# A change to a kernel

A Trainium2 kernel in raw Bass. Each change is traced through the code before it is run; then its result is given, and at the end why.

## The inputs

From the reference program:

~~~python
kernel_name = 'mk_adaln_ffn_d2_seqx_r4_3d198b'
~~~

The reference program's inputs, by name, type and shape:

~~~text
x: float32 [32, 64, 1024]
cond_128: float32 [32, 128]
fside_S_0: float32 [64]
L0_cond_W0: float32 [128, 128]
L0_cond_b0: float32 [128]
L0_cond_W1: float32 [128, 128]
L0_cond_b1: float32 [128]
L0_cond_W2: float32 [128, 8]
L0_cond_b2: float32 [8]
L0_cond_weight: float32 [8, 64, 64, 1]
L0_cond_bias_k: float32 [8, 64]
L0_ffn_weight: float32 [1024, 1024]
L0_ffn_bias: float32 [1024]
L0_ffn_gate_w: float32 [8, 1024]
L0_ffn_in_channel_scale: float32 [8, 1024]
L0_ffn_out_channel_scale: float32 [8, 1024]
L1_cond_weight: float32 [64, 16, 9]
L1_cond_c_weight: float32 [64, 128]
L1_ffn_W: float32 [1024, 1024]
L1_ffn_b: float32 [1024]
L1_ffn_Wq: float32 [256, 1024]
L1_ffn_Wk: float32 [256, 1024]
L1_ffn_A: float32 [8, 16, 1024]
L1_ffn_Bm: float32 [8, 1024, 16]
~~~

## The kernel

This version passes the check below. Parts that the changes do not touch are left out, as marked.

~~~python
from contextlib import ExitStack
import concourse.bass as bass
from concourse import mybir
F32 = mybir.dt.float32
F32R = mybir.dt.float32r
ALU = mybir.AluOpType
ACT = mybir.ActivationFunctionType
AX = mybir.AxisListType
P = 128
B, S, H = 32, 64, 1024
TILES = B * S // P
PAIRS = TILES // 2
L8 = H // P
HALF = 512
E = 8
K8 = 8
R = 16
DK = 32
GROUPS, CG, TAPS = 4, 16, 9
NBG = 2 * GROUPS
NB = P + 1
NQK = 2 * E * DK
NA = E * R
NH = (NQK + NA) // 2
NW = 2 * NH + HALF
EP = 32
C_W0, C_CT, C_B0, C_B1 = 0, 128, 160, 161
C_W1, C_W2, C_CW = 162, 290, 298
C_GATE, C_ID, C_SEL = 362, 618, 746
C_RLO, C_SLO, C_SSG = 754, 755, 756
C_END = 757
PRODUCTS = ((0, 0), (0, 1), (1, 0))
TURN_AT, BLOCK_AT, SUM_AT, CONV0_AT = 7, 18, 26, 8
SIGNS_FIRST = 4
LORA_AT = 11
R_B2, R_FS, R_BK = 0, 8, 72
R_HALF, R_TILE, R_END = 136, 264, 392
def adaln_ffn_kernel(nc, x, consts, rows, mix, wsign, scales, bias0, toep, wearly, wlate, bm, bias1, out):
    x1_dram = nc.dram_tensor("x1_scratch", (TILES * P, H), F32, kind="Internal").ap()
    rows_dram = nc.dram_tensor("token_rows_scratch", (2, B, S), F32, kind="Internal").ap()
    aggb_row = rows_dram[0:1].rearrange("a b s -> a (b s)")
    ctx_row = rows_dram[1:2].rearrange("a b s -> a (b s)")
    ctx = ExitStack()
    with ctx:
        def sb(name, shape, dt=F32):
            return ctx.enter_context(nc.sbuf_tensor(name, shape, dt))
        def sem(name):
            return ctx.enter_context(nc.semaphore(name))
        def sems(name):
            return [sem(f"{name}{p}") for p in range(2)]
        cst = sb("cst", [P, C_END])
        rws = sb("rws", [64, R_END])
        late = sb("late", [P, 2 * L8 * HALF], F32R)
        early = sb("early", [P, 2, L8, NW], F32R)
        lora = sb("lora", [P, 2, H], F32R)
        band = sb("band", [P, 2 * GROUPS, P])
        late_raw = sb("late_raw", [P, 2, H])
        stage = sb("stage", [P, 2, NW])
        scale_w = sb("scale_w", [P, HALF], F32R)
        parts = sb("parts", [P, 2, 2, L8, P], F32R)
        y_t = sb("y_t", [P, 2, L8, P])
        work = sb("work", [P, 3, H])
        xs = sb("xs", [P, 2, H])
        raw = sb("raw", [P, 2, NBG, NB])
        mix_w = sb("mix_w", [P, S, K8])
        weighted = sb("weighted", [P, S, K8])
        agg = sb("agg", [P, 2, S])
        att_bc = sb("att_bc", [P, TILES, K8])
        bias_bc = sb("bias_bc", [P, H])
        row_bc = sb("row_bc", [P, 2, P])
        routing = sb("routing", [P, P])
        routing_hi = sb("routing_hi", [P, P], F32R)
# ... lines 73 to 78 left out
        hid = sb("hid", [P, 2, B])
        att = sb("att", [B, 64])
        att_t = sb("att_t", [K8, B])
        tok_rows = sb("tok_rows", [B, 2, S])
        signs = late[:, :].rearrange("p (c n) -> p c n", c=L8)
        wlate_s = late[:, :].rearrange("p (a c n) -> p a c n", a=2, c=L8)
        z_t = y_t[:, 0, :, :]
        os_sb = work[:, 0, :]
        resid = work[:, 1:3, :]
        sign_src = [stage[:, 0, 0:H], stage[:, 1, 0:H], late_raw[:, 0, :], late_raw[:, 1, :], os_sb,
                    band[:, :, :].rearrange("p a n -> p (a n)"), resid[:, 0, :], resid[:, 1, :]]
        att_tiles = wh[0:B, :].rearrange("b (t k) -> b t k", t=TILES)
        att_rep = qk[0:K8, :, :].rearrange("k a n -> k (a n)").rearrange("k (b r) -> k b r", b=4)
        late_src = [late_raw[:, 0, :], late_raw[:, 1, :], stage[:, 1, 0:H], xs[:, 0, :]]
        ident = cst[:, C_ID:C_ID + P]
        bank = [ctx.enter_context(nc.psum_tensor(f"bank{k}", [P, HALF], F32)) for k in range(8)]
        consts_loaded = [sem(f"consts_loaded{k}") for k in range(3)]
        rows_loaded = sem("rows_loaded")
        mix_loaded = sem("mix_loaded")
        scales_loaded = sem("scales_loaded")
        bias0_loaded = sem("bias0_loaded")
        bias1_loaded = sem("bias1_loaded")
        x_loaded = sems("x_loaded")
        x_again_loaded = sems("x_again_loaded")
        aggb_loaded = sems("aggb_loaded")
        ctx_loaded = sems("ctx_loaded")
        stage_loaded = sems("stage_loaded")
        stage_hi = sems("stage_hi")
        stage_lo = sems("stage_lo")
# ... lines 108 to 110 left out
        ctx_done = sem("ctx_done")
        att_step = sem("att_step")
        att_exp = sem("att_exp")
        att_turned = sem("att_turned")
        att_t_ready = sem("att_t_ready")
        aggb_done = sem("aggb_done")
        tok_rows_ready = sem("tok_rows_ready")
        att_rep_ready = sem("att_rep_ready")
        att_tiled = sem("att_tiled")
        att_spread = sem("att_spread")
        att_bc_ready = sem("att_bc_ready")
        first_rows_done = sem("first_rows_done")
        first_rows_ready = sem("first_rows_ready")
        sign_loaded = [sem(f"sign_loaded{c}") for c in range(L8)]
        signs_ready = sem("signs_ready")
        agg_weighted = sem("agg_weighted")
        agg_ready = sem("agg_ready")
# ... lines 128 to 181 left out
        def tile_rows(dram, t):
            return dram[bass.ds(t * P, P), :]
        @block.sync
        def _(sp):
            def load_x(i, p):
                sp.dma_start(xs[:, p, :], tile_rows(x, 2 * i + p)).then_inc(x_loaded[p], 16)
            def load_row(row, i, p, loaded):
                src = row[0:1, bass.ds((2 * i + p) * P, P)]
                sp.dma_start(row_bc[:, p, :], src.broadcast_to([P, P])).then_inc(loaded[p], 16)
            def load_stage(p, src, n):
                sp.dma_start(stage[:, p, 0:n], src).then_inc(stage_loaded[p], 16)
            def load_consts(k, lo, hi):
                sp.dma_start(cst[:, lo:hi], consts[:, lo:hi]).then_inc(consts_loaded[k], 16)
            def load_sign(c):
                sp.dma_start(sign_src[c], wsign[:, c, :]).then_inc(sign_loaded[c], 16)
            load_consts(0, C_W0, C_W1)
            sp.dma_start(rws[:, :], rows).then_inc(rows_loaded, 16)
            load_consts(2, C_GATE, C_END)
            load_x(0, 0)
            for c in range(3):
                load_sign(c)
            sp.dma_start(bias_bc[:, 0:HALF], scales).then_inc(scales_loaded, 16)
            load_sign(3)
            load_x(0, 1)
            for c in range(4, L8):
                load_sign(c)
            sp.wait_ge(tok_rows_ready, 2)
            sp.dma_start(rows_dram.rearrange("a b s -> b a s"), tok_rows[:, :, :]).then_inc(rows_stored, 16)
            def load_next(i, p, biased):
                sp.wait_ge(y_biased, biased)
                load_x(i, p)
                load_row(aggb_row, i, p, aggb_loaded)
            def load_again(i, p):
                sp.dma_start(resid[:, p, :], tile_rows(x, 2 * i + p)).then_inc(x_again_loaded[p], 16)
            sp.wait_ge(rows_stored, 16)
            load_next(1, 0, 2)
            for p in range(2):
                sp.wait_ge(signs_ready, 7 + p)
                load_again(0, p)
            sp.wait_ge(scale_ready, 1)
            sp.dma_start(bias_bc[:, :], bias0.broadcast_to([P, H])).then_inc(bias0_loaded, 16)
            load_next(1, 1, 4)
            late_pairs = wlate.rearrange("q (k c) n -> k q (c n)", c=2)
# ... lines 225 to 230 left out
            def store_x1(i, p):
                sp.wait_ge(x1_ready, 4 * i + 2 * p + 2)
                sp.dma_start(tile_rows(x1_dram, 2 * i + p), resid[:, p, :]).then_inc(x1_stored[p], 16)
            def replace_x1(i, p):
                store_x1(i, p)
                sp.wait_ge(x1_stored[p], 16 * (i + 1))
                load_again(i + 1, p)
            def next_chunk(i):
                sp.wait_ge(stage_hi[0], i + 1)
                sp.wait_ge(stage_lo[0], i + 1)
                load_stage(0, wearly[:, bass.ds(i + 1, 1), :].rearrange("p a n -> p (a n)"), NW)
# ... lines 242 to 254 left out
            sp.dma_start(stage[:, 1, 0:H], late_pairs[2]).then_inc(late_loaded[2], 16)
            sp.wait_ge(y_done, 2 * TILES - 2)
            sp.dma_start(xs[:, 0, :], late_pairs[3]).then_inc(late_loaded[3], 16)
            for p in range(2):
# ... lines 259 to 262 left out
            def load_raw(i, p):
                sp.wait_ge(x1_stored[p], 16 * (i + 1))
                src = tile_rows(x1_dram, 2 * i + p).rearrange("(n c) (l q) -> l c n q", c=CG, l=L8)
                half = L8 // 2
                for lo in range(2):
                    for l in range(half):
                        part = (lo * half + l) * CG
                        at = 1 - lo
                        sp.dma_start(raw[part:part + CG, p, :, at:at + P],
                                     src[(1 - lo) * half + l]).then_inc(raw_loaded[p], 16)
# ... lines 273 to 275 left out
            replace_x1(last - 1, 1)
            sp.wait_ge(xb_ready, 2 * TILES)
            sp.dma_start(bias_bc[:, :], bias1.broadcast_to([P, H])).then_inc(bias1_loaded, 16)
            store_x1(last, 0)
            store_x1(last, 1)
            def load_resid(i, p):
                sp.dma_start(resid[:, p, :], tile_rows(x1_dram, 2 * i + p)).then_inc(resid_loaded[p], 16)
# ... lines 283 to 285 left out
            def store_out(i, p, both):
                sp.wait_ge(out_ready, both)
                sp.dma_start(tile_rows(out, 2 * i + p), resid[:, p, :]).then_inc(out_stored[p], 16)
# ... lines 289 to 295 left out
                    sp.wait_ge(out_stored[p], 16 * (i + 1))
                    load_resid(i + 1, p)
            store_out(last, 0, 4 * last + 2)
            for h in range(2):
                sp.wait_ge(out_ready, 4 * last + 3 + h)
                cols = slice(h * HALF, (h + 1) * HALF)
                sp.dma_start(tile_rows(out, TILES - 1)[:, cols], resid[:, 1, cols]).then_inc(out_stored[1], 16)
            for p in range(2):
                sp.wait_ge(out_stored[p], 16 * (PAIRS + p))
        @block.tensor
        def _(pe):
            mm = nc.tensor.matmul
            pe.wait_ge(consts_loaded[0], 16)
            mm(bank[0][:, 0:B], cst[:, C_W0:C_W0 + P], cst[:, C_CT:C_CT + B], start=True, stop=True).then_inc(mlp_done, 1)
            pe.wait_ge(consts_loaded[1], 16)
            pe.wait_ge(mlp_act, 1)
            mm(bank[0][:, B:2 * B], cst[:, C_W1:C_W1 + P], hid[:, 0, :], start=True, stop=True).then_inc(mlp_done, 1)
            pe.wait_ge(mlp_act, 2)
            mm(bank[2][0:B, 0:K8], hid[:, 1, :], cst[:, C_W2:C_W2 + K8], start=True, stop=True).then_inc(mlp_done, 1)
            mm(bank[7][0:B, 0:S], cst[:, C_CT:C_CT + B], cst[:, C_CW:C_CW + S], start=True, stop=True).then_inc(ctx_done, 1)
            pe.wait_ge(consts_loaded[2], 16)
            pe.wait_ge(att_tiled, 1)
            mm(bank[2][:, 0:P], rws[0:B, R_HALF:R_HALF + P], wh[0:B, :], start=True, stop=True).then_inc(att_spread, 1)
            nc.tensor.transpose(bank[3][0:K8, 0:B], att[:, 32:32 + K8], ident[0:B, 0:B]).then_inc(att_turned, 1)
            bias_k = rws[0:K8, R_BK:R_BK + S]
            pe.wait_ge(att_t_ready, 1)
            mm(bank[5][0:B, 0:S], att_t[:, :], bias_k, start=True, stop=True).then_inc(aggb_done, 1)
            pe.wait_ge(att_rep_ready, 1)
            for b in range(4):
                last = mm(bank[4][:, b * S:(b + 1) * S], att_rep[:, b, :], bias_k, start=True, stop=True)
            last.then_inc(first_rows_done, 1)
            def inputs_of_y(i, p):
                pe.wait_ge(x_loaded[p], 16 * (i + 1))
                pe.wait_ge(agg_ready, 2 * i + p + 1)
            def product_y(i, p):
                for c in range(L8):
                    for b in range(2):
                        for g in range(2):
                            at = c * P + g * S
                            rows = slice(b * S, (b + 1) * S)
                            made = mm(bank[b][g * S:(g + 1) * S, c * S:(c + 1) * S], xs[rows, p, at:at + S],
                                      agg[rows, p, :], start=True, stop=True)
                        if c == L8 - 1:
                            made.then_inc(y_done, 1)
            def product_logits(i, p, first_tile=False):
                pe.wait_ge(y_biased, 4 * i + 2 * p + 2)
                if not first_tile:
                    pe.wait_ge(gate_exp, 2 * i + p)
                for c in range(L8):
                    at = slice(EP * (c % 4), EP * (c % 4) + EP)
                    made = mm(bank[2][at, 0:P], cst[:, C_GATE + c * EP:C_GATE + (c + 1) * EP], y_t[:, p, c, :],
                              start=(c < 4), stop=(c >= 4))
                made.then_inc(logits_made, 1)
            def sum_logits(i, p, first_tile=False):
                pe.wait_ge(logits_copied, 2 * i + p + 1)
                if not first_tile:
                    pe.wait_ge(u_ready, 4 * i + 2 * p - 1)
                mm(bank[2][:, 0:E], logits_t[:, :], cst[:, C_SEL:C_SEL + E], start=True, stop=True).then_inc(logits_done, 1)
            def turn_routing(i, p, first_tile=False):
                pe.wait_ge(routing_ready, 2 * i + p + 1)
                if not first_tile:
                    pe.wait_ge(u_ready, 4 * i + 2 * p)
                nc.tensor.transpose(bank[3][:, 0:P], routing[:, :], ident).then_inc(routing_turned, 1)
            def product_scales(i, p, first_tile=False, copied=1):
                pe.wait_ge(routing_split, 2 * i + p + 1)
                pe.wait_ge(logits_copied, 2 * i + p + copied)
                if not first_tile:
                    pe.wait_ge(out_scale_ready, 4 * i + 2 * p)
                for c in range(4):
                    for h in range(2):
                        rows = slice(32 * h, 32 * h + 32)
                        made = mm(bank[2 + h][:, c * P:(c + 1) * P], scale_w[rows, c * P:(c + 1) * P],
                                  routing_t[rows, :], start=True, stop=True)
                        if c == 3:
                            made.then_inc(in_scale_done, 1)
                    if c < 2:
                        rows = slice(64 + 32 * c, 96 + 32 * c)
                        mm(bank[6 + c][:, :], routing_t[rows, :], scale_w[rows, :], start=True,
                           stop=True).then_inc(out_scale_done, 1)
            def ffn0_step(i, p, k, first_tile=False):
                h, c, a = k // 16, k % 16 // 8 * 4 + k % 4, k % 8 // 4
                if k in (0, 8):
                    pe.wait_ge(u_hi, 4 * i + 2 * p + 1 + k // 8)
                if k in (4, 12):
                    pe.wait_ge(u_lo, 4 * i + 2 * p + 1 + k // 8)
                if k % 16 == 0 and not first_tile:
                    pe.wait_ge(scaled, 4 * i + 2 * p - 1 + h)
                if first_tile and h == 0 and a == 0:
                    pe.wait_ge(signs_ready, c + 1)
                last = mm(bank[4 + h][:, :], parts[:, p, a, c, :], signs[:, c, h * HALF:(h + 1) * HALF],
                          start=(k % 16 == 0), stop=(k % 16 == 15))
                if k % 16 == 15:
                    last.then_inc(ffn0_done, 1)
            inputs_of_y(0, 0)
            product_y(0, 0)
            inputs_of_y(0, 1)
            product_logits(0, 0, True)
            product_y(0, 1)
            sum_logits(0, 0, True)
            turn_routing(0, 0, True)
            pe.wait_ge(scale_ready, 1)
            product_scales(0, 0, True)
            def period0(i, p, one, two=None, three=None):
                for k in range(32):
                    if k == TURN_AT:
                        turn_routing(*one)
                    if k == BLOCK_AT:
                        if three:
                            inputs_of_y(*three)
                        if two:
                            product_logits(*two)
                        if three:
                            product_y(*three)
                        product_scales(*one, copied=2 if two else 1)
                    if k == SUM_AT and two:
                        sum_logits(*two)
                    ffn0_step(i, p, k)
            for k in range(32):
                if k == 6:
                    pe.wait_ge(u_ready, 1)
                    product_logits(0, 1)
                if k == 10:
                    inputs_of_y(1, 0)
                    sum_logits(0, 1)
                    product_y(1, 0)
                if k == 16:
                    turn_routing(0, 1)
                if k == 22:
                    inputs_of_y(1, 1)
                    product_logits(1, 0)
                    product_y(1, 1)
                    product_scales(0, 1, copied=2)
                if k == 28:
                    sum_logits(1, 0)
                ffn0_step(0, 0, k, True)
            period0(0, 1, (1, 0), (1, 1), (2, 0))
            with pe.Fori(1, PAIRS - 2) as i:
# ... lines 433 to 438 left out
            def inputs_of_conv(i, p):
                pe.wait_ge(raw_loaded[p], (i + 1) * (16 * L8))
            def product_conv(p, other):
                low, high = slice(0, S), slice(S, P)
                steps = ((low, 1, slice(0, P)), (high, 0, slice(0, P)), (low, 0, low), (high, 1, high))
                for n in range(NBG):
                    for k, (rows, s, cols) in enumerate(steps):
                        into = (bank[n // 4], bank[other + n // 4])[k % 2]
                        at = (n % 4) * P
# ... lines 448 to 453 left out
            for k in range(32):
                if k == CONV0_AT:
                    pe.wait_ge(y_biased, 2 * TILES)
                    pe.wait_ge(band_loaded, 16)
                    pe.wait_ge(pads_zeroed, 2)
                    pe.wait_ge(u_ready, 2 * TILES)
                    inputs_of_conv(0, 0)
                    product_conv(0, 2)
                ffn0_step(last_i, 1, k)
            def z_step(dst, w, p, k, close=True):
                c, (a, b) = k // 3, PRODUCTS[k % 3]
                return mm(dst, parts[:, p, a, c, :], w(b, c), start=(k == 0), stop=(close and k == 23))
            def period1(i, p, ni, q, late_ready=None):
                pe.wait_ge(z_hi, 4 * i + 2 * p + 2)
                pe.wait_ge(z_lo, 4 * i + 2 * p + 2)
                for h in range(2):
                    for k in range(24):
                        if h == 1 and k == 12 and ni is not None:
                            inputs_of_conv(ni, q)
                            if late_ready:
                                pe.wait_ge(out_scale_ready, 2 * TILES)
                            else:
                                pe.wait_ge(out_ready, 4 * i + 2 * p)
# ... lines 477 to 480 left out
                if late_ready:
                    pe.wait_ge(scaled, 2 * TILES)
                o = [bank[4 + 2 * p], bank[5 + 2 * p]]
                for k in range(24):
# ... lines 485 to 490 left out
                def add_lora(h):
                    for k, (a, b) in enumerate(PRODUCTS):
                        last = mm(o[h][:, :], wh_t[:, a, :], lora[:, b, h * HALF:(h + 1) * HALF],
                                  start=False, stop=(k == 2))
                    last.then_inc(ffn1_done, 1)
# ... lines 496 to 506 left out
            pe.wait_ge(z_biased, 2)
            pe.wait_ge(u_ready, 2 * TILES)
            period1(0, 0, 0, 1, True)
            def gates(i, p):
                pe.wait_ge(qk_mult, 2 * i + p)
                pe.wait_ge(z_biased, 4 * i + 2 * p + 2)
# ... lines 513 to 516 left out
                    gates(i, p)
                    pe.wait_ge(out_ready, 4 * i + 2 * p - 2)
                    period1(i, p, i + p, 1 - p)
            gates(last_i, 0)
            pe.wait_ge(out_ready, 4 * last_i - 2)
            period1(last_i, 0, last_i, 1)
            gates(last_i, 1)
            pe.wait_ge(out_ready, 4 * last_i)
            period1(last_i, 1, None, None)
        @block.scalar
        def _(act):
            do = nc.scalar.activation
            act.dma_start(cst[:, C_W1:C_GATE], consts[:, C_W1:C_GATE]).then_inc(consts_loaded[1], 16)
            act.dma_start(mix_w[:, :, :], mix).then_inc(mix_loaded, 16)
            for k in range(2):
                act.wait_ge(mlp_done, k + 1)
                do(hid[:, k, :], bank[0][:, k * B:(k + 1) * B], ACT.Gelu,
                   bias=cst[:, C_B0 + k:C_B0 + k + 1]).then_inc(mlp_act, 1)
            act.wait_ge(att_step, 2)
            do(att[:, 16:16 + K8], att[:, 0:K8], ACT.Exp, bias=att[:, 8:9], accum_out=att[:, 9:10]).then_inc(att_exp, 1)
            act.wait_ge(att_turned, 1)
            do(att_t[:, :], bank[3][0:K8, 0:B], ACT.Copy).then_inc(att_t_ready, 1)
            do(att_rep[:, :, :], bank[3][0:K8, 0:4].rearrange("k (b a) -> k b a", a=1).broadcast_to([K8, 4, P]),
               ACT.Copy).then_inc(att_rep_ready, 1)
            act.wait_ge(first_rows_done, 1)
            do(row_bc[:, :, :].rearrange("p a n -> p (a n)"), bank[4][:, 0:2 * P], ACT.Copy).then_inc(first_rows_ready, 1)
            def take_signs(c):
                act.wait_ge(sign_loaded[c], 16)
                do(signs[:, c, :], sign_src[c], ACT.Sign).then_inc(signs_ready, 1)
            for c in range(SIGNS_FIRST - 1):
                take_signs(c)
            act.wait_ge(scales_loaded, 16)
            do(scale_w[:, :], bias_bc[:, 0:HALF], ACT.Copy, scale=cst[:, C_SSG:C_SSG + 1]).then_inc(scale_hi, 1)
            take_signs(SIGNS_FIRST - 1)
            def copy_logits(i, p):
                act.wait_ge(logits_made, 2 * i + p + 1)
                do(logits_t[:, :], bank[2][:, 0:P], ACT.Copy).then_inc(logits_copied, 1)
            def gate_exps(i, p):
                act.wait_ge(gate_max, 2 * i + p + 1)
                do(gate[:, 8:16], bank[2][:, 0:E], ACT.Exp, bias=gate[:, 0:1], accum_out=gate[:, 1:2]).then_inc(gate_exp, 1)
            def spread_routing(i, p):
                act.wait_ge(gate_rcp, 2 * i + p + 1)
                do(routing[:, :].rearrange("p (a e) -> p a e", e=E),
                   gate[:, 8:16].rearrange("p (a e) -> p a e", a=1).broadcast_to([P, P // E, E]), ACT.Copy,
                   scale=gate[:, 4:5]).then_inc(routing_ready, 1)
            def round_routing(i, p):
                act.wait_ge(routing_turned, 2 * i + p + 1)
                do(routing_hi[:, :], bank[3][:, 0:P], ACT.Copy).then_inc(routing_rounded, 1)
            def round_parts(i, p, src, ready, done, cols, halves=(0, 1)):
                for h in halves:
                    act.wait_ge(ready, 4 * i + 2 * p + h + 1)
                    do(cols(parts[:, p, 0], h), cols(src, h), ACT.Copy).then_inc(done, 1)
            by_block = lambda a, h: a[:, 4 * h:4 * h + 4, :]
            by_token = lambda a, h: a[:, :, 64 * h:64 * h + 64]
            def copy_out_scale(i, p, h, reused=True):
                act.wait_ge(out_scale_done, 4 * i + 2 * p + h + 1)
                if reused:
                    act.wait_ge(x1_ready, 4 * i + 2 * p - 1 + h)
                do(os_sb[:, h * HALF:(h + 1) * HALF], bank[6 + h][:, :], ACT.Copy).then_inc(out_scale_ready, 1)
            def round_stage(p, n, loaded, dst):
                act.wait_ge(stage_loaded[p], loaded)
                do(dst, stage[:, p, 0:n], ACT.Copy).then_inc(stage_hi[p], 1)
            def round_u(i, p, fresh=False):
                if not fresh:
                    act.wait_ge(ffn0_done, 4 * i + 2 * p - 2)
                round_parts(i, p, y_t[:, p], u_ready, u_hi, by_block)
            copy_logits(0, 0)
            take_signs(SIGNS_FIRST)
            gate_exps(0, 0)
            spread_routing(0, 0)
            take_signs(SIGNS_FIRST + 1)
            round_routing(0, 0)
            take_signs(SIGNS_FIRST + 2)
            act.wait_ge(signs_ready, SIGNS_FIRST + 3)
            round_u(0, 0, True)
            take_signs(SIGNS_FIRST + 3)
            copy_out_scale(0, 0, 0, False)
            copy_out_scale(0, 0, 1, False)
            copy_logits(0, 1)
            gate_exps(0, 1)
            spread_routing(0, 1)
            act.wait_ge(signs_ready, L8)
            round_routing(0, 1)
            copy_logits(1, 0)
            round_u(0, 1, True)
            gate_exps(1, 0)
            spread_routing(1, 0)
            copy_out_scale(0, 1, 0)
            round_stage(1, H, 16, lora[:, 0, :])
            def period0(i, p, one, two=None, chunk=None):
                if one:
                    round_routing(*one)
                copy_out_scale(i, p, 1)
                if chunk is not None:
                    round_stage(0, NW, (chunk + 1) * 16, early[:, 0, bass.ds(chunk, 1), :].rearrange("p a n -> p (a n)"))
                if two:
                    copy_logits(*two)
                if one:
                    round_u(*one)
                if two:
                    gate_exps(*two)
                    spread_routing(*two)
                if one:
                    copy_out_scale(*one, 0)
            period0(0, 1, (1, 0), (1, 1), 0)
            with act.Fori(1, PAIRS - 1) as i:
                period0(i, 0, (i, 1), (i + 1, 0))
                period0(i, 1, (i + 1, 0), (i + 1, 1), i)
            last = PAIRS - 1
            period0(last, 0, (last, 1))
            period0(last, 1, None, None, last)
            act.wait_ge(ffn0_done, 2 * TILES - 2)
            round_parts(0, 0, z_t, z_biased, z_hi, by_token)
            act.wait_ge(ffn0_done, 2 * TILES)
            for k in range(4):
                act.wait_ge(late_loaded[k], 16)
                do(wlate_s[:, 0, 2 * k:2 * k + 2, :].rearrange("p c n -> p (c n)"), late_src[k],
                   ACT.Copy).then_inc(late_hi, 1)
            def period1(i, p, ni, q):
                nq, n0 = NQK // 2, NH - NQK // 2
                act.wait_ge(qk_done, 4 * i + 2 * p + 1)
                do(qk[:, 0, 0:n0], bank[2][:, nq:NH], ACT.Copy).then_inc(k_copied, 1)
                act.wait_ge(qk_done, 4 * i + 2 * p + 2)
                do(qk[:, 0, n0:nq], bank[3][:, 0:nq - n0], ACT.Copy).then_inc(k_copied, 1)
                act.wait_ge(score_max, 4 * i + 2 * p + 2)
                do(gate[:, 16:24], gate[:, 24:32], ACT.Exp, bias=gate[:, 2:3], scale=float(DK) ** -0.5,
                   accum_out=gate[:, 3:4]).then_inc(score_exp, 1)
                if ni is not None:
                    round_parts(ni, q, z_t, z_biased, z_hi, by_token, (0,))
                act.wait_ge(wh_turned, 2 * i + p + 1)
                do(wh_t[:, 0, :], bank[3][:, NH:NH + P], ACT.Copy).then_inc(wh_hi, 1)
                if ni is not None:
                    round_parts(ni, q, z_t, z_biased, z_hi, by_token, (1,))
            with act.Fori(0, PAIRS - 1) as i:
                period1(i, 0, i, 1)
                period1(i, 1, i + 1, 0)
            last = PAIRS - 1
            period1(last, 0, last, 1)
            period1(last, 1, None, None)
        @block.vector
        def _(dve):
            v = nc.vector
            v.memset(raw[0:64, :, :, 0:1], 0.0).then_inc(pads_zeroed, 1)
            v.memset(raw[64:128, :, :, P:NB], 0.0).then_inc(pads_zeroed, 1)
            dve.wait_ge(rows_loaded, 16)
            dve.wait_ge(mlp_done, 3)
            v.tensor_tensor(att[:, 0:K8], bank[2][0:B, 0:K8], rws[0:B, R_B2:R_B2 + K8], ALU.add).then_inc(att_step, 1)
            dve.wait_ge(att_step, 1)
            v.tensor_reduce(att[:, 8:9], att[:, 0:K8], AX.X, ALU.max, negate=True).then_inc(att_step, 1)
            dve.wait_ge(att_exp, 1)
            v.reciprocal(att[:, 10:11], att[:, 9:10]).then_inc(att_step, 1)
            dve.wait_ge(att_step, 3)
            v.tensor_scalar(att[:, 32:32 + K8], att[:, 16:16 + K8], att[:, 10:11], None, ALU.mult).then_inc(att_step, 1)
            dve.wait_ge(att_step, 4)
            v.tensor_tensor(att_tiles, att[:, 32:32 + K8].rearrange("b (t k) -> b t k", t=1).broadcast_to([B, TILES, K8]),
                            rws[0:B, R_TILE:R_TILE + P].rearrange("b (t k) -> b t k", t=TILES), ALU.mult).then_inc(att_tiled, 1)
            dve.wait_ge(att_spread, 1)
            v.tensor_copy(att_bc[:, :, :].rearrange("p t k -> p (t k)"), bank[2][:, 0:P]).then_inc(att_bc_ready, 1)
            def mix_kernels(i, p, first_tile=False):
                t = 2 * i + p
                if not first_tile:
                    dve.wait_ge(agg_ready, t)
                v.tensor_tensor(weighted[:, :, :], mix_w[:, :, :], att_bc[:, bass.ds(t, 1), :].broadcast_to([P, S, K8]),
                                ALU.mult).then_inc(agg_weighted, 1)
                dve.wait_ge(agg_weighted, t + 1)
                v.tensor_reduce(agg[:, p, :], weighted[:, :, :], AX.X, ALU.add).then_inc(agg_ready, 1)
            dve.wait_ge(mix_loaded, 16)
            dve.wait_ge(att_bc_ready, 1)
            mix_kernels(0, 0, True)
            dve.wait_ge(ctx_done, 1)
            v.tensor_tensor(tok_rows[:, 1, :], bank[7][0:B, 0:S], rws[0:B, R_FS:R_FS + S], ALU.add).then_inc(tok_rows_ready, 1)
            dve.wait_ge(aggb_done, 1)
            v.tensor_copy(tok_rows[:, 0, :], bank[5][0:B, 0:S]).then_inc(tok_rows_ready, 1)
            def add_mix_bias(i, p, first_tiles=False):
                if first_tiles:
                    dve.wait_ge(first_rows_ready, 1)
                else:
                    dve.wait_ge(aggb_loaded[p], 16 * i)
                    dve.wait_ge(u_lo, 4 * i + 2 * p - 2)
                for b in range(2):
                    dve.wait_ge(y_done, 4 * i + 2 * p + b + 1)
                    tokens = slice(b * S, (b + 1) * S)
                    v.tensor_tensor(y_t[:, p, :, tokens], bank[b][:, :].rearrange("p (c t) -> p c t", c=L8),
                                    row_bc[:, p:p + 1, tokens].broadcast_to([P, L8, S]), ALU.add).then_inc(y_biased, 1)
            def route_max(i, p):
                dve.wait_ge(logits_done, 2 * i + p + 1)
                v.tensor_reduce(gate[:, 0:1], bank[2][:, 0:E], AX.X, ALU.max, negate=True).then_inc(gate_max, 1)
            def route_sum(i, p):
                dve.wait_ge(gate_exp, 2 * i + p + 1)
                v.reciprocal(gate[:, 4:5], gate[:, 1:2]).then_inc(gate_rcp, 1)
            def split_routing(i, p):
                dve.wait_ge(routing_rounded, 2 * i + p + 1)
                v.scalar_tensor_tensor(routing_t[:, :], routing_hi[:, :].bitcast(F32), cst[:, C_RLO:C_RLO + 1],
                                       bank[3][:, 0:P], ALU.mult, ALU.add).then_inc(routing_split, 1)
            def scale_in(i, p):
                for h in range(2):
                    dve.wait_ge(in_scale_done, 4 * i + 2 * p + h + 1)
                    y_h = y_t[:, p, 4 * h:4 * h + 4, :]
                    v.tensor_tensor(y_h, bank[2 + h][:, :].rearrange("p (c t) -> p c t", c=4), y_h,
                                    ALU.mult).then_inc(u_ready, 1)
            def take_rest(i, p, src, rounded, done, cols, halves=(0, 1)):
                for h in halves:
                    dve.wait_ge(rounded, 4 * i + 2 * p + h + 1)
                    v.tensor_tensor(cols(parts[:, p, 1], h), cols(src, h), cols(parts[:, p, 0], h).bitcast(F32),
                                    ALU.subtract).then_inc(done, 1)
            def scale_out(i, p, h):
                dve.wait_ge(ffn0_done, 4 * i + 2 * p + h + 1)
                dve.wait_ge(out_scale_ready, 4 * i + 2 * p + h + 1)
                o = os_sb[:, h * HALF:(h + 1) * HALF]
                v.tensor_tensor(o, bank[4 + h][:, :], o, ALU.mult).then_inc(scaled, 1)
            by_block = lambda a, h: a[:, 4 * h:4 * h + 4, :]
            by_token = lambda a, h: a[:, :, 64 * h:64 * h + 64]
            def rest_of_u(i, p, h):
                take_rest(i, p, y_t[:, p], u_hi, u_lo, by_block, (h,))
            add_mix_bias(0, 0, True)
            dve.wait_ge(scale_hi, 1)
            v.scalar_tensor_tensor(scale_w[:, :], bias_bc[:, 0:HALF], cst[:, C_SLO:C_SLO + 1], scale_w[:, :].bitcast(F32),
                                   ALU.mult, ALU.add).then_inc(scale_ready, 1)
            mix_kernels(0, 1)
            route_max(0, 0)
            route_sum(0, 0)
            split_routing(0, 0)
            scale_in(0, 0)
            rest_of_u(0, 0, 0)
            add_mix_bias(0, 1, True)
            rest_of_u(0, 0, 1)
            mix_kernels(1, 0)
            route_max(0, 1)
            route_sum(0, 1)
            mix_kernels(1, 1)
            add_mix_bias(1, 0)
            split_routing(0, 1)
# ... lines 749 to 754 left out
            add_mix_bias(1, 1)
            mix_kernels(2, 0)
            def period0(i, p, before, one, two=None, three=None, four=None):
                scale_out(*before, 1)
                split_routing(*one)
                if four:
                    mix_kernels(*four)
                scale_out(i, p, 0)
                scale_in(*one)
                rest_of_u(*one, 0)
                if two:
                    route_max(*two)
                rest_of_u(*one, 1)
                if two:
                    route_sum(*two)
                if three:
                    add_mix_bias(*three)
# ... lines 772 to 780 left out
            def add_context(i, p, other, halves=(0, 1)):
# ... lines 782 to 784 left out
                for h in halves:
# ... lines 786 to 792 left out
                    v.tensor_tensor(zt, by_group(bank[other + h]), zt, ALU.add).then_inc(z_biased, 1)
            dve.wait_ge(u_lo, 2 * TILES)
            add_context(0, 0, 2)
            take_rest(0, 0, z_t, z_hi, z_lo, by_token)
            scale_out(last, 1, 0)
            scale_out(last, 1, 1)
            def rest_of_late(k):
                dve.wait_ge(late_hi, k + 1)
                cols = slice(2 * k, 2 * k + 2)
                hi, lo = (wlate_s[:, a, cols, :].rearrange("p c n -> p (c n)") for a in range(2))
                v.tensor_tensor(lo, late_src[k], hi.bitcast(F32), ALU.subtract).then_inc(late_lo, 1)
            rest_of_late(1)
            rest_of_late(3)
            def period1(i, p, ni, q):
                t1 = 2 * i + p + 1
                dve.wait_ge(k_copied, 2 * t1)
                v.tensor_tensor(qk[:, 1, :], bank[2][:, 0:NQK // 2], qk[:, 0, :], ALU.mult).then_inc(qk_mult, 1)
                dve.wait_ge(qk_mult, t1)
                v.tensor_reduce(gate[:, 24:32], qk[:, 1, :].rearrange("p (e d) -> p e d", e=E), AX.X,
                                ALU.add).then_inc(scores_ready, 1)
                dve.wait_ge(scores_ready, t1)
                v.tensor_reduce(gate[:, 5:6], gate[:, 24:32], AX.X, ALU.max, negate=True).then_inc(score_max, 1)
                dve.wait_ge(score_max, 2 * t1 - 1)
                v.tensor_scalar(gate[:, 2:3], gate[:, 5:6], float(DK) ** -0.5, None, ALU.mult).then_inc(score_max, 1)
                dve.wait_ge(score_exp, t1)
                v.reciprocal(gate[:, 6:7], gate[:, 3:4]).then_inc(score_rcp, 1)
                dve.wait_ge(score_rcp, t1)
                w = gate[:, 16:24].rearrange("p (e a) -> p e a", a=1).broadcast_to([P, E, R])
                v.scalar_tensor_tensor(wh[:, :].rearrange("p (e r) -> p e r", e=E), w, gate[:, 6:7],
                                       bank[3][:, NH - NA:NH].rearrange("p (e r) -> p e r", e=E),
                                       ALU.mult, ALU.mult).then_inc(wh_ready, 1)
                if ni is not None:
                    add_context(ni, q, 4 + 2 * q, (0,))
# ... lines 826 to 843 left out
        def _(pool):
            g = nc.gpsimd
            def add_bias0(i, p):
                pool.wait_ge(x_again_loaded[p], 16 * (i + 1))
                g.tensor_tensor(resid[:, p, :], resid[:, p, :], bias_bc[:, :], ALU.add).then_inc(xb_ready, 2)
            def make_x1(i, p, h):
                pool.wait_ge(xb_ready, 4 * i + 2 * p + 2)
                pool.wait_ge(scaled, 4 * i + 2 * p + h + 1)
                cols = slice(h * HALF, (h + 1) * HALF)
                g.tensor_tensor(resid[:, p, cols], os_sb[:, cols], resid[:, p, cols], ALU.add).then_inc(x1_ready, 1)
            def rest_of_stage(p, n, rounded, dst, hi):
                pool.wait_ge(stage_hi[p], rounded)
                g.tensor_tensor(dst, stage[:, p, 0:n], hi.bitcast(F32), ALU.subtract).then_inc(stage_lo[p], 1)
            def period0(before, now, chunk=None):
                make_x1(*before, 1)
                add_bias0(*now)
                if chunk is not None:
                    hi, lo = (early[:, a, bass.ds(chunk, 1), :].rearrange("p a n -> p (a n)") for a in range(2))
                    rest_of_stage(0, NW, chunk + 1, lo, hi)
                make_x1(*now, 0)
            pool.wait_ge(u_lo, 2)
            pool.wait_ge(bias0_loaded, 16)
            add_bias0(0, 0)
            make_x1(0, 0, 0)
            period0((0, 0), (0, 1), 0)
            rest_of_stage(1, H, 1, lora[:, 1, :], lora[:, 0, :])
            with pool.Fori(1, PAIRS) as i:
                period0((i - 1, 1), (i, 0))
                period0((i, 0), (i, 1), i)
            last = PAIRS - 1
            make_x1(last, 1, 1)
            for k in (0, 2):
                pool.wait_ge(late_hi, k + 1)
                hi, lo = (wlate_s[:, a, 2 * k:2 * k + 2, :].rearrange("p c n -> p (c n)") for a in range(2))
                g.tensor_tensor(lo, late_src[k], hi.bitcast(F32), ALU.subtract).then_inc(late_lo, 1)
            pool.wait_ge(bias1_loaded, 16)
            def add_bias1(i, p):
                pool.wait_ge(resid_loaded[p], 16 * (i + 1))
                g.tensor_tensor(resid[:, p, :], resid[:, p, :], bias_bc[:, :], ALU.add).then_inc(resid_ready, 1)
            with pool.Fori(0, PAIRS - 1) as i:
                for p in range(2):
                    add_bias1(i, p)
            add_bias1(last, 0)
            add_bias1(last, 1)
_INS = ["x", "consts", "rows", "mix", "wsign", "scales", "bias0", "toep", "wearly", "wlate", "bm", "bias1"]
def lay_out(a):
# ... lines 890 to 895 left out
    consts = z(P, C_END)
# ... lines 897 to 906 left out
    rows = z(64, R_END)
# ... lines 908 to 916 left out
    mix = np.tile(f["L0_cond_weight"].reshape(K8, S, S).transpose(2, 1, 0), (2, 1, 1))
    scales = np.concatenate([np.tile(perm(f[name], 1)[:, h * HALF:(h + 1) * HALF], (4, 1))
# ... lines 919 to 934 left out
def kernel(**inputs):
# ... lines 936 to 941 left out
    for name in _INS:
        a = np.ascontiguousarray(given[name])
        arrays[f"in_{name}"] = a
        args.append(nc.dram_tensor(f"in_{name}", a.shape, mybir.dt.from_np(a.dtype), kind="ExternalInput").ap())
    out = nc.dram_tensor("out_tokens", (TILES * P, H), F32, kind="ExternalOutput").ap()
# ... lines 947 to 951 left out
~~~

## The check

Each version is built for the chip and then run in the instruction-level simulator with its race detector on. The run must end, and the outputs must be finite and agree with the reference within bounds. A version can fail by a data race, a semaphore race, a deadlock, NaN or inf, wrong values, a read of memory that it has not written, or a refusal by the build. The simulator fills memory that was never written with NaN and refuses most reads of bytes that still belong to an earlier tile. The race detector takes semaphore waits and drains, with what follows from them, as order. Queue order serves between TensorE's matmuls and transposes, except in the row-tile case below; on another engine it does not order a compute instruction's write after an earlier compute instruction's read, whatever the distance. It also counts as data races, when nothing orders them, two engines on one PSUM bank and 32-partition quadrant, reads included; two matmuls from different row tiles of one tiling mode into one bank and quadrant; and two Pool instructions in which different Q7 cores both read or both write the same 16 partitions, the cores being counted from each operand's start partition. A wait on an engine's compute instruction covers its earlier compute instructions. Most reads of SBUF or PSUM bytes last written under another tensor's name are refused, padding included.

## Change 1, to the kernel above

~~~diff
--- before.py
+++ after.py
@@ -31,7 +31,6 @@
 C_END = 757
 PRODUCTS = ((0, 0), (0, 1), (1, 0))
 TURN_AT, BLOCK_AT, SUM_AT, CONV0_AT = 7, 18, 26, 8
-SIGNS_FIRST = 4
 LORA_AT = 11
 R_B2, R_FS, R_BK = 0, 8, 72
 R_HALF, R_TILE, R_END = 136, 264, 392
@@ -92,6 +91,7 @@
         late_src = [late_raw[:, 0, :], late_raw[:, 1, :], stage[:, 1, 0:H], xs[:, 0, :]]
         ident = cst[:, C_ID:C_ID + P]
         bank = [ctx.enter_context(nc.psum_tensor(f"bank{k}", [P, HALF], F32)) for k in range(8)]
+        idle_operand_cleared = sem("idle_operand_cleared")
         consts_loaded = [sem(f"consts_loaded{k}") for k in range(3)]
         rows_loaded = sem("rows_loaded")
         mix_loaded = sem("mix_loaded")
@@ -195,13 +195,14 @@
             def load_sign(c):
                 sp.dma_start(sign_src[c], wsign[:, c, :]).then_inc(sign_loaded[c], 16)
             load_consts(0, C_W0, C_W1)
-            sp.dma_start(rws[:, :], rows).then_inc(rows_loaded, 16)
+            load_consts(1, C_W1, C_GATE)
             load_consts(2, C_GATE, C_END)
             load_x(0, 0)
-            for c in range(3):
+            for c in range(2):
                 load_sign(c)
             sp.dma_start(bias_bc[:, 0:HALF], scales).then_inc(scales_loaded, 16)
-            load_sign(3)
+            for c in range(2, 4):
+                load_sign(c)
             load_x(0, 1)
             for c in range(4, L8):
                 load_sign(c)
@@ -305,6 +306,11 @@
         @block.tensor
         def _(pe):
             mm = nc.tensor.matmul
+            def keep_busy(operand, *columns):
+                for n in columns:
+                    mm(bank[4][:, 0:n], operand[:, 0:P], operand[:, 0:n], start=True, stop=True)
+            pe.wait_ge(idle_operand_cleared, 1)
+            keep_busy(weighted[:, :, :].rearrange("p s k -> p (s k)"), HALF, P)
             pe.wait_ge(consts_loaded[0], 16)
             mm(bank[0][:, 0:B], cst[:, C_W0:C_W0 + P], cst[:, C_CT:C_CT + B], start=True, stop=True).then_inc(mlp_done, 1)
             pe.wait_ge(consts_loaded[1], 16)
@@ -313,17 +319,23 @@
             pe.wait_ge(mlp_act, 2)
             mm(bank[2][0:B, 0:K8], hid[:, 1, :], cst[:, C_W2:C_W2 + K8], start=True, stop=True).then_inc(mlp_done, 1)
             mm(bank[7][0:B, 0:S], cst[:, C_CT:C_CT + B], cst[:, C_CW:C_CW + S], start=True, stop=True).then_inc(ctx_done, 1)
+            keep_busy(cst, 2 * P)
             pe.wait_ge(consts_loaded[2], 16)
+            keep_busy(cst, 2 * P)
             pe.wait_ge(att_tiled, 1)
             mm(bank[2][:, 0:P], rws[0:B, R_HALF:R_HALF + P], wh[0:B, :], start=True, stop=True).then_inc(att_spread, 1)
+            pe.wait_ge(att_step, 4)
             nc.tensor.transpose(bank[3][0:K8, 0:B], att[:, 32:32 + K8], ident[0:B, 0:B]).then_inc(att_turned, 1)
             bias_k = rws[0:K8, R_BK:R_BK + S]
+            def first_rows(p):
+                pe.wait_ge(att_rep_ready, p + 1)
+                for b in range(2 * p, 2 * p + 2):
+                    last = mm(bank[4 + 2 * p][:, b * S:(b + 1) * S], att_rep[:, b, :], bias_k, start=True, stop=True)
+                last.then_inc(first_rows_done, 1)
+            keep_busy(cst, P // 2)
+            first_rows(0)
             pe.wait_ge(att_t_ready, 1)
             mm(bank[5][0:B, 0:S], att_t[:, :], bias_k, start=True, stop=True).then_inc(aggb_done, 1)
-            pe.wait_ge(att_rep_ready, 1)
-            for b in range(4):
-                last = mm(bank[4][:, b * S:(b + 1) * S], att_rep[:, b, :], bias_k, start=True, stop=True)
-            last.then_inc(first_rows_done, 1)
             def inputs_of_y(i, p):
                 pe.wait_ge(x_loaded[p], 16 * (i + 1))
                 pe.wait_ge(agg_ready, 2 * i + p + 1)
@@ -388,11 +400,15 @@
                     last.then_inc(ffn0_done, 1)
             inputs_of_y(0, 0)
             product_y(0, 0)
+            first_rows(1)
+            pe.wait_ge(first_rows_ready, 1)
+            keep_busy(cst, P)
+            product_logits(0, 0, True)
+            sum_logits(0, 0, True)
             inputs_of_y(0, 1)
-            product_logits(0, 0, True)
             product_y(0, 1)
-            sum_logits(0, 0, True)
             turn_routing(0, 0, True)
+            keep_busy(cst, P, P)
             pe.wait_ge(scale_ready, 1)
             product_scales(0, 0, True)
             def period0(i, p, one, two=None, three=None):
@@ -526,7 +542,7 @@
         @block.scalar
         def _(act):
             do = nc.scalar.activation
-            act.dma_start(cst[:, C_W1:C_GATE], consts[:, C_W1:C_GATE]).then_inc(consts_loaded[1], 16)
+            act.dma_start(rws[:, :], rows).then_inc(rows_loaded, 16)
             act.dma_start(mix_w[:, :, :], mix).then_inc(mix_loaded, 16)
             for k in range(2):
                 act.wait_ge(mlp_done, k + 1)
@@ -535,19 +551,25 @@
             act.wait_ge(att_step, 2)
             do(att[:, 16:16 + K8], att[:, 0:K8], ACT.Exp, bias=att[:, 8:9], accum_out=att[:, 9:10]).then_inc(att_exp, 1)
             act.wait_ge(att_turned, 1)
+            def repeat_first(p):
+                pair = bank[3][0:K8, 2 * p:2 * p + 2].rearrange("k (b a) -> k b a", a=1)
+                do(att_rep[:, 2 * p:2 * p + 2, :], pair.broadcast_to([K8, 2, P]), ACT.Copy).then_inc(att_rep_ready, 1)
+            def copy_first(p):
+                act.wait_ge(first_rows_done, p + 1)
+                do(row_bc[:, p, :], bank[4 + 2 * p][:, p * P:(p + 1) * P], ACT.Copy).then_inc(first_rows_ready, 1)
+            repeat_first(0)
             do(att_t[:, :], bank[3][0:K8, 0:B], ACT.Copy).then_inc(att_t_ready, 1)
-            do(att_rep[:, :, :], bank[3][0:K8, 0:4].rearrange("k (b a) -> k b a", a=1).broadcast_to([K8, 4, P]),
-               ACT.Copy).then_inc(att_rep_ready, 1)
-            act.wait_ge(first_rows_done, 1)
-            do(row_bc[:, :, :].rearrange("p a n -> p (a n)"), bank[4][:, 0:2 * P], ACT.Copy).then_inc(first_rows_ready, 1)
+            repeat_first(1)
+            copy_first(0)
             def take_signs(c):
                 act.wait_ge(sign_loaded[c], 16)
                 do(signs[:, c, :], sign_src[c], ACT.Sign).then_inc(signs_ready, 1)
-            for c in range(SIGNS_FIRST - 1):
+            for c in range(2):
                 take_signs(c)
             act.wait_ge(scales_loaded, 16)
             do(scale_w[:, :], bias_bc[:, 0:HALF], ACT.Copy, scale=cst[:, C_SSG:C_SSG + 1]).then_inc(scale_hi, 1)
-            take_signs(SIGNS_FIRST - 1)
+            copy_first(1)
+            take_signs(2)
             def copy_logits(i, p):
                 act.wait_ge(logits_made, 2 * i + p + 1)
                 do(logits_t[:, :], bank[2][:, 0:P], ACT.Copy).then_inc(logits_copied, 1)
@@ -581,15 +603,15 @@
                     act.wait_ge(ffn0_done, 4 * i + 2 * p - 2)
                 round_parts(i, p, y_t[:, p], u_ready, u_hi, by_block)
             copy_logits(0, 0)
-            take_signs(SIGNS_FIRST)
             gate_exps(0, 0)
             spread_routing(0, 0)
-            take_signs(SIGNS_FIRST + 1)
             round_routing(0, 0)
-            take_signs(SIGNS_FIRST + 2)
-            act.wait_ge(signs_ready, SIGNS_FIRST + 3)
+            take_signs(3)
+            take_signs(4)
+            act.wait_ge(signs_ready, 5)
             round_u(0, 0, True)
-            take_signs(SIGNS_FIRST + 3)
+            for c in range(5, L8):
+                take_signs(c)
             copy_out_scale(0, 0, 0, False)
             copy_out_scale(0, 0, 1, False)
             copy_logits(0, 1)
@@ -656,6 +678,7 @@
         @block.vector
         def _(dve):
             v = nc.vector
+            v.memset(weighted[:, :, :], 0.0).then_inc(idle_operand_cleared, 1)
             v.memset(raw[0:64, :, :, 0:1], 0.0).then_inc(pads_zeroed, 1)
             v.memset(raw[64:128, :, :, P:NB], 0.0).then_inc(pads_zeroed, 1)
             dve.wait_ge(rows_loaded, 16)
@@ -666,10 +689,10 @@
             dve.wait_ge(att_exp, 1)
             v.reciprocal(att[:, 10:11], att[:, 9:10]).then_inc(att_step, 1)
             dve.wait_ge(att_step, 3)
+            v.scalar_tensor_tensor(att_tiles, att[:, 16:16 + K8].rearrange("b (t k) -> b t k", t=1).broadcast_to([B, TILES, K8]),
+                                   att[:, 10:11], rws[0:B, R_TILE:R_TILE + P].rearrange("b (t k) -> b t k", t=TILES),
+                                   ALU.mult, ALU.mult).then_inc(att_tiled, 1)
             v.tensor_scalar(att[:, 32:32 + K8], att[:, 16:16 + K8], att[:, 10:11], None, ALU.mult).then_inc(att_step, 1)
-            dve.wait_ge(att_step, 4)
-            v.tensor_tensor(att_tiles, att[:, 32:32 + K8].rearrange("b (t k) -> b t k", t=1).broadcast_to([B, TILES, K8]),
-                            rws[0:B, R_TILE:R_TILE + P].rearrange("b (t k) -> b t k", t=TILES), ALU.mult).then_inc(att_tiled, 1)
             dve.wait_ge(att_spread, 1)
             v.tensor_copy(att_bc[:, :, :].rearrange("p t k -> p (t k)"), bank[2][:, 0:P]).then_inc(att_bc_ready, 1)
             def mix_kernels(i, p, first_tile=False):
@@ -685,11 +708,12 @@
             mix_kernels(0, 0, True)
             dve.wait_ge(ctx_done, 1)
             v.tensor_tensor(tok_rows[:, 1, :], bank[7][0:B, 0:S], rws[0:B, R_FS:R_FS + S], ALU.add).then_inc(tok_rows_ready, 1)
+            mix_kernels(0, 1)
             dve.wait_ge(aggb_done, 1)
             v.tensor_copy(tok_rows[:, 0, :], bank[5][0:B, 0:S]).then_inc(tok_rows_ready, 1)
             def add_mix_bias(i, p, first_tiles=False):
                 if first_tiles:
-                    dve.wait_ge(first_rows_ready, 1)
+                    dve.wait_ge(first_rows_ready, p + 1)
                 else:
                     dve.wait_ge(aggb_loaded[p], 16 * i)
                     dve.wait_ge(u_lo, 4 * i + 2 * p - 2)
@@ -732,7 +756,6 @@
             dve.wait_ge(scale_hi, 1)
             v.scalar_tensor_tensor(scale_w[:, :], bias_bc[:, 0:HALF], cst[:, C_SLO:C_SLO + 1], scale_w[:, :].bitcast(F32),
                                    ALU.mult, ALU.add).then_inc(scale_ready, 1)
-            mix_kernels(0, 1)
             route_max(0, 0)
             route_sum(0, 0)
             split_routing(0, 0)
~~~

### Trace

1. Hunks in order.
- `SIGNS_FIRST` removed; semaphore `idle_operand_cleared` added.
- SP: loads `consts_loaded[1]` in place of `rws`; `scales` load moves ahead of sign 2.
- PE: `keep_busy` matmuls into `bank[4]` (operand `weighted`, then `cst`); `pe.wait_ge(att_step, 4)`; `first_rows(p)` into `bank[4 + 2 * p]`; pair-0 prologue reordered.
- ACT: loads `rws`; `repeat_first`, `copy_first` (`att_rep`, `row_bc`, banks 3, 4, 6); `take_signs` reordered.
- DVE: memset of `weighted`; fused `att_tiles`; `mix_kernels(0, 1)` earlier; `first_rows_ready` wait becomes `p + 1`.

2. DMA swap. Each of `consts_loaded[1]` and `rows_loaded` still gets one increment of 16. PE reads `rws` after `att_tiled`, which follows `dve.wait_ge(rows_loaded, 16)`. Covered.

3. First `keep_busy`. `weighted` is 64 × 8 = 512 fp32 columns; outputs are 512 and 128 columns, within one bank. The memset precedes the read through `idle_operand_cleared`. Is the rewrite in `mix_kernels(0, 0, True)` ordered after the PE read? It follows `dve.wait_ge(mlp_done, 3)`, incremented by later matmuls, and a wait covers the engine's earlier instructions. It is also after the memset by the same chain. Closed.

4. `keep_busy(cst, ...)` reads at most `cst[:, 0:256]`. Columns 0 to 161 come with `consts_loaded[0]`, 162 to 361 with `consts_loaded[1]`. PE has waited on both before the first such call. All written, fp32 like the other `cst` matmuls.

5. Bank 4 against ACT. PE order: `keep_busy(cst, P // 2)`, then `first_rows(0)` writes columns 0:64 and 64:128 with `start=True`, and `first_rows_done` becomes 1. `copy_first(0)` reads `bank[4][:, 0:128]` and raises `first_rows_ready` to 1. The next write, `keep_busy(cst, P)`, sits behind `pe.wait_ge(first_rows_ready, 1)`. Later `keep_busy(cst, P, P)` and `ffn0_step` follow it. No engine collision.

6. Row tiles on bank 4. `keep_busy` contracts over 128 rows, `first_rows` over rows 0:8. The Trainium skill, page "PSUM — Partial Sum Buffer", places the collision between different row tiles of one tiling mode, and states that matmuls start and complete in program order. Both start at row 0 and differ in mode. `keep_busy(cst, P // 2)` is also separated from `first_rows(0)` only by queue order, which the check accepts for this pair.

7. Bank 6. `first_rows(1)`: b = 2, 3 write columns 128:192 and 192:256; `copy_first(1)` reads `bank[6][:, 128:256]`. Indices match, and `row_bc[:, 1, :]` gets batches 2 and 3 as before. The next write is `product_scales(0, 0, True)` with rows 64:96. It waits `routing_split` 1, from `routing_rounded` 1, incremented by ACT after `copy_first(1)`; that ACT copy waited on `first_rows_done` 2. So both the read and the matmul of the other row tile are ordered ahead.

8. Other neighbours on PE. The `aggb_done` matmul writes bank 5, `product_y(0, 0)` banks 0 and 1. Does `product_y(0, 0)` overrun the Gelu reads of bank 0? PE waited `mlp_act` 2. `product_y(0, 1)` overwrites banks 0 and 1 after `add_mix_bias(0, 0, True)` read them: `product_logits(0, 0, True)` waits `y_biased` 2 earlier on PE. Its own row tiles go to different banks (`bank[b]`).

9. Banks 2 and 3. `product_logits(0, 0)` writes bank 2 after DVE's `att_bc` copy, an earlier DVE instruction than the `y_biased` increments. `sum_logits` waits `logits_copied` 1. `turn_routing(0, 0)` writes bank 3 behind `routing_ready` 1, an ACT increment later than `repeat_first(1)` and the `att_t` copy. Ordered.

10. Fused attention. `att_tiles` = exp × reciprocal × `rws`, the same product. It waits `att_step` 3 for `att[:, 10:11]`; the exp values come through `att_exp`. All inputs start at partition 0. `att_tiled` no longer implies `att[:, 32:40]` is written; the new `pe.wait_ge(att_step, 4)` supplies that. `att_step` increments are all on DVE, counts 1 to 4 unchanged. The removed `dve.wait_ge(att_step, 4)` guarded only the removed reader.

11. Moved `mix_kernels(0, 1)`. With t = 1 it waits `agg_ready` 1 before rewriting `weighted`, and writes `agg[:, 1, :]` for the first time. Later `mix_kernels(1, 0)` overwrites `agg[:, 0, :]` after `y_done` waits; `mix_kernels(1, 1)` follows `add_mix_bias(0, 1, True)`, which waits `y_done` 3 and 4. `tok_rows_ready` still reaches 2 from DVE only.

12. Signs and aliases. `signs_ready` counts c in order 0 to 7. `round_u(0, 0, True)` now precedes signs 5 to 7; it touches `y_t` and `parts`, none of `sign_src`. `copy_out_scale(0, 0, 0, False)` writes `os_sb`, which is `sign_src[4]`, on the engine that read it. Is that write after read ordered? `act.wait_ge(signs_ready, 5)` follows `take_signs(4)` and closes it. `resid` sources 6 and 7: SP waits `signs_ready` 7 + p before `load_again`. `band`, `stage` and `late_raw` reloads lie in left-out lines and are not judged; `act.wait_ge(signs_ready, L8)` remains.

13. Pool start. `pool.wait_ge(u_lo, 2)` once implied signs up to 6. `add_bias0(0, 0)` writes `resid[:, 0, :]` after `x_again_loaded[0]`, which follows `signs_ready` 7. Still ordered. SP's `bias0` load waits `scale_ready` 1, after both readers of `bias_bc[:, 0:HALF]`.

14. `row_bc` reloads. `load_next(1, 0, 2)` waits `y_biased` 2, which follows `first_rows_ready` 1; it writes `row_bc[:, 0, :]` only, disjoint from `copy_first(1)`. `load_next(1, 1, 4)` follows `first_rows_ready` 2. The two increments come from ACT in order, so each wait names one instruction.

15. Cycles? ACT `copy_first(0)` needs `first_rows(0)`, which needs `repeat_first(0)`, already issued. `copy_first(1)` needs `first_rows(1)`, behind `product_y(0, 0)`, which needs `agg_ready` 1 and `x_loaded[0]`; neither depends on later ACT work. DVE's `scale_hi` wait is met before `copy_first(1)`. `inputs_of_y(0, 1)` needs `agg_ready` 2, now early. `turn_routing` needs `spread_routing`, fed by `sum_logits`, which now precedes it with DVE `route_max` and `route_sum` free. In the k loop, `ffn0_step` waits `signs_ready` 5 to 8 at k = 8 to 11; ACT issues signs 5 to 7 after `round_u(0, 0)`, before `copy_logits(0, 1)`. At k = 10 `sum_logits(0, 1)` waits `logits_copied` 2, behind `copy_out_scale`, whose `out_scale_done` was issued earlier. SP issues all sign loads before its first wait. `load_again(0, 0)` waits on signs that need `u_ready` 2, which needs nothing SP issues later. The chain runs through.

16. Weighing. No fault was found in the printed lines; `add_context`, `kernel`, `lay_out`, `period1` and `product_conv` are partly left out. The riskiest new access is `keep_busy(cst, P)` writing bank 4 near ACT's `copy_first(0)` read, closed by `pe.wait_ge(first_rows_ready, 1)`. Next comes the `os_sb` reuse, closed by `act.wait_ge(signs_ready, 5)`. The version is expected to pass.

Verdict before the run: it passes the check (chance of passing: 82 in 100).

### Result

The version passed the check. It also gave the right result on a Trainium2 chip.

## Why change 1 passed

A near version failed with a data race:

~~~text
PsumBankConflict: PSUM bank conflict (core 0): PE WRITE(bank4) and the earlier Activation READ(bank4) both use PSUM bank 4, partitions 0-31, and nothing orders them: the earlier instruction is Activation instruction #9 and engine PE is only synchronized with Activation instructions through #8.
Prior Instruction I-2420 : ACT Activation wait:S[first_rows_done]>=1 out=[dt.float32@row_bc_set:[[256, 128], [1, 128]]] in=[dt.float32@bank4_set:[[512, 128], [1, 128]], 0, 1, 0] func=ActivationFunctionType.Copy  update:S[first_rows_ready]++1
[cut]
~~~

From that version to this one:

~~~diff
--- before.py
+++ after.py
@@ -309,5 +309,5 @@
             def keep_busy(operand, *columns):
                 for n in columns:
-                    mm(bank[6][:, 0:n], operand[:, 0:P], operand[:, 0:n], start=True, stop=True)
+                    mm(bank[4][:, 0:n], operand[:, 0:P], operand[:, 0:n], start=True, stop=True)
             pe.wait_ge(idle_operand_cleared, 1)
             keep_busy(weighted[:, :, :].rearrange("p s k -> p (s k)"), HALF, P)
@@ -331,5 +331,5 @@
                 pe.wait_ge(att_rep_ready, p + 1)
                 for b in range(2 * p, 2 * p + 2):
-                    last = mm(bank[4][:, b * S:(b + 1) * S], att_rep[:, b, :], bias_k, start=True, stop=True)
+                    last = mm(bank[4 + 2 * p][:, b * S:(b + 1) * S], att_rep[:, b, :], bias_k, start=True, stop=True)
                 last.then_inc(first_rows_done, 1)
             keep_busy(cst, P // 2)
@@ -402,4 +402,5 @@
             product_y(0, 0)
             first_rows(1)
+            pe.wait_ge(first_rows_ready, 1)
             keep_busy(cst, P)
             product_logits(0, 0, True)
@@ -556,5 +557,5 @@
             def copy_first(p):
                 act.wait_ge(first_rows_done, p + 1)
-                do(row_bc[:, p, :], bank[4][:, p * P:(p + 1) * P], ACT.Copy).then_inc(first_rows_ready, 1)
+                do(row_bc[:, p, :], bank[4 + 2 * p][:, p * P:(p + 1) * P], ACT.Copy).then_inc(first_rows_ready, 1)
             repeat_first(0)
             do(att_t[:, :], bank[3][0:K8, 0:B], ACT.Copy).then_inc(att_t_ready, 1)
~~~

The weak place is ACT's `copy_first(0)` reading `bank[4]` while PE keeps issuing matmuls. The rule comes from the check and from the Trainium skill, page "PSUM — Partial Sum Buffer": two engines on one bank and quadrant collide even at disjoint columns. The message agrees.

In the near version `first_rows(1)` wrote `bank[4]` columns 128:256 while `copy_first(0)` read columns 0:128. The read is named: I-2420, waiting `first_rows_done>=1`. Counting ACT's two DMAs, `repeat_first(1)` is #8 and `copy_first(0)` is #9, so `pe.wait_ge(att_rep_ready, p + 1)` orders PE only through #8. The printed message does not show the write; it is likely the first matmul of `first_rows(1)`, since `keep_busy` wrote `bank[6]` there.

Here `bank[4 + 2 * p]` sends `first_rows(1)` and `copy_first(1)` to bank 6. `keep_busy` now writes bank 4, so `pe.wait_ge(first_rows_ready, 1)` stands before `keep_busy(cst, P)` and covers #9; a version without that wait is not run. Bank 6 is next written in `product_scales`, behind `routing_split`, which follows `routing_rounded`, an ACT increment later than `copy_first(1)`.

Before the change all four matmuls preceded the single `first_rows_done` increment, so the copy met no later write until the well-ordered `ffn0_step`.

The trace in hindsight. Steps 5 and 7 decided it: bank 4 is guarded by `pe.wait_ge(first_rows_ready, 1)`, and `first_rows(1)` lands in bank 6. Step 14 is false in "it writes `row_bc[:, 0, :]` only": `load_next` also runs `load_x`, writing `xs[:, 0, :]`; `y_biased` 2 follows `y_done` 2, so that write is ordered after `product_y(0, 0)`. Step 12 left the `band`, `stage` and `late_raw` reloads to left-out lines; the pass settles that the check finds no race there after the sign reorder. Step 6 assumed the 8-row and 128-row matmuls on bank 4 are ordered by the queue; the check accepted that pair.

To carry over. When one matmul-then-copy step through PSUM is split into two halves, or filler matmuls are added, check that each later PE write to a bank is ordered after the copy that reads that bank (here through its increment or a later ACT increment), or goes to another bank or quadrant. Disjoint columns in one bank and quadrant do not separate two engines.
